# Two masked deformable convolution layers followed by row and column attention

A Trainium2 kernel in raw Bass, and a series of changes to it. Each change is traced through the code, then its result is given.

Eight images are handled as four pairs: for each pair `convolve` runs two deformable layers and the convolutions after them, and `attend` runs the attention parts. PE multiplies into two PSUM rings, `work` and `att`, and sums the taps in `ysum`; ACT and DVE empty the rings and compute weights and activations, Pool pads images and takes differences, and the sync engine loads `x` and stores `out`. `run` does `convolve(0)`, then in a loop mixes the parts of `attend(n)` into `convolve(n + 1)`, and ends with the last `attend`. Order comes from counting semaphores: a `Signal` gives the count for pair `i` and step `k`, with one extra when primed, and a `Ring` gives `filled` and `may_fill` for its slots. DVE also flags offsets beyond `REACH` in `wide` and posts `reach_flag`.

## The inputs

The reference program's inputs, by name, type and shape:

~~~text
x: float32 [8, 64, 24, 24]
L0_conv_w_off: float32 [27, 64, 3, 3]
L0_conv_b_off: float32 [27]
L0_conv_w_dcn: float32 [64, 64, 3, 3]
L0_conv_b_dcn: float32 [64]
L0_conv_gamma: float32 [64]
L0_conv_beta: float32 [64]
L0_conv_running_mean: float32 [64]
L0_conv_running_var: float32 [64]
L1_conv_w_off: float32 [27, 64, 3, 3]
L1_conv_b_off: float32 [27]
L1_conv_w_conv: float32 [64, 64, 3, 3]
L1_conv_b_conv: float32 [64]
L1_conv_gamma: float32 [64]
L1_conv_beta: float32 [64]
L1_conv_run_mean: float32 [64]
L1_conv_run_var: float32 [64]
L2_conv_w1: float32 [64, 64, 3, 3]
L2_conv_w2: float32 [64, 64, 3, 3]
L2_conv_w_mask: float32 [1, 64, 1, 1]
L2_conv_b_mask: float32 [1]
L3_conv_w_q_right: float32 [1, 64]
L3_conv_w_v_right: float32 [32, 64]
L3_conv_w_up: float32 [64, 32]
L3_conv_b_up: float32 [64]
L3_conv_w_q_left: float32 [32, 64]
L3_conv_w_v_left: float32 [32, 64]
L3_conv_cr_wq: float32 [8, 64]
L3_conv_cr_bq: float32 [8]
L3_conv_cr_wk: float32 [8, 64]
L3_conv_cr_bk: float32 [8]
L3_conv_cr_wv: float32 [64, 64]
L3_conv_cr_bv: float32 [64]
L3_conv_gamma: float32 [1]
~~~

## The kernel

This version passes the check below. Parts that the changes do not touch are left out, as marked.

~~~python
import itertools
from contextlib import ExitStack
import numpy as np
from concourse import bass, mybir
ALU = mybir.AluOpType
ACT = mybir.ActivationFunctionType
AX = mybir.AxisListType.X
F32 = mybir.dt.float32
F16 = mybir.dt.float16
B, C, H, W = 8, 64, 24, 24
HW = H * W
PAIRS = B // 2
HP, WP = H + 2, W + 2
HALF = HW // 2
HR = H // 2
TAPS = 9
EPS = 1e-5
SIDE = 8
NT = H // SIDE
TILES = NT * NT
SCALE16 = 1024.0
REACH = (2, 1)
REACH_MARGIN = 0.01
GUARD = 8
G = 4
NG = H // G
GP = G * W
CQ = 8
CM = 32
MASKED = -1e30
OFFSET_MAX = 1024.0
LOGIT_MIN = -80.0
LOGIT_MAX = 3e38
MASK_SCALE = 16384.0
GRID_SCALE = 32.0
FIRST = ("woff", "bn", "boff", "grid", "bup", "selp", "bounds", "part")
def row_window(l, ky, cy):
    shift = ky - 1
    first = max(0, cy * SIDE - REACH[l] - shift)
    last = min(H, cy * SIDE + SIDE + REACH[l] - shift)
    return first, last
def row_windows(l, ky):
    return [row_window(l, ky, cy) for cy in range(NT)]
def n_rows(l):
    return H + 4 * REACH[l]
def width(l):
    return SIDE + 2 * REACH[l]
def column(l, kx, cx):
    c0 = cx * SIDE - REACH[l] - (kx - 1)
    return c0, max(0, c0), min(W, c0 + width(l))
class Signal:
    def __init__(self, nc, ctx, name, per_pair, primed=False):
        self.sem = ctx.enter_context(nc.semaphore(name))
        self.per_pair = per_pair
        self.primed = int(primed)
    def __call__(self, i, k):
        assert 1 - self.primed <= k <= self.per_pair, k
        return self.sem, i * self.per_pair + (k + self.primed)
class Ring:
    def __init__(self, nc, ctx, name, tiles, items, fills=lambda item: 1):
        n = len(tiles)
        self.tiles = tiles
# ... lines 63 to 72 left out
    def tile(self, item):
        return self.tiles[self.place[item][0]]
    def filled(self, i, item):
        slot, n = self.place[item]
        return self.full[slot](i, n)
    def emptied(self, i, item):
        signal, k = self.read[item]
        return signal(i, k)
    def may_fill(self, i, item):
        if self.before[item] is None:
            return self.read[self.last[self.place[item][0]]][0](i, 0)
        return self.emptied(i, self.before[item])
    def full_sem(self, item):
        return self.full[self.place[item][0]].sem
WIDE_BATCHES = 2 * (9 + 9 + TAPS * NT)
PARTS = [(name,) for name in ("pool", "theta", "pixel", "ctx", "scale")]
PARTS += [(name, x) for x in range(3) for name in ("qkv", "energy", "exp", "log", "lse", "gap", "turn", "out", "mix")]
Z_ACT = (0, 1, 2, 5)
Z_DVE = tuple(t for t in range(TILES) if t not in Z_ACT)
PREPARE = """z0 z1 exp z2 log y0 mask | x0 z3 m0 x1 m1 | reach z4 y1 x2 m2 | z5 y2 z6 | z7 z8 |""".split()
BARS = PREPARE.count("|")
STEPS_PER_LAYER = 1 + BARS + TAPS
PART_STEP = [n * 2 * STEPS_PER_LAYER // len(PARTS) for n in range(len(PARTS))]
def preparation(between, l, kinds):
    step = l * STEPS_PER_LAYER
    for item in PREPARE:
        if item == "|":
            step += 1
            between(step)
        elif item in kinds:
            yield item, 0
        elif item[1:].isdigit() and item[0] in kinds:
            yield item[0], int(item[1:])
def step_tap(l, k):
    return l * STEPS_PER_LAYER + 1 + BARS + k
def parts_at(step):
    return [part for part, at in zip(PARTS, PART_STEP) if at == step]
def build(nc, a, out):
    ctx = ExitStack()
    with ctx:
        def sb(name, shape, dt=F32):
            return ctx.enter_context(nc.sbuf_tensor(name, shape, dt))
        primed = []
        def sig(name, per_pair, reused=False):
            signal = Signal(nc, ctx, name, per_pair, primed=reused)
            if reused:
                primed.append(signal)
            return signal
        work_t = [ctx.enter_context(nc.psum_tensor(f"work{s}_ps", [128, 2, 512], F32)) for s in range(2)]
        att_t = [ctx.enter_context(nc.psum_tensor(f"att{s}_ps", [128, 512], F32)) for s in range(2)]
        ysum = ctx.enter_context(nc.psum_tensor("ysum", [128, 2, 512], F32))
# ... lines 124 to 173 left out
        first_loaded = ctx.enter_context(nc.semaphore("offset_consts_loaded"))
        loaded = ctx.enter_context(nc.semaphore("consts_loaded"))
        s_border = ctx.enter_context(nc.semaphore("first_border_set"))
        other_borders = ctx.enter_context(nc.semaphore("borders_set"))
        s_bn = ctx.enter_context(nc.semaphore("bn_step"))
# ... lines 179 to 197 left out
        wide_full = ctx.enter_context(nc.semaphore("wide_full"))
        wide_read = ctx.enter_context(nc.semaphore("wide_read"))
# ... lines 200 to 304 left out
        NMX, SUM, RCP, XS, XR, CTX, SE, SA, SR, XM, XA, AVG, U, BUPN = 0, 2, 4, 6, 7, 8, 9, 10, 11, 12, 13, 14, 15, 16
        def rows(buf, r0, r1):
            return buf[:, r0 + 1:r1 + 1, 1:W + 1]
        def halves(buf):
            return buf.rearrange("p (b n) -> p b n", b=2)
        def by_image(buf, s):
            return buf[:].rearrange("p g (d s) v -> p (g d) s v", s=2)[:, :, s, :]
        def grid3(buf):
            return buf.rearrange("p (h w) -> p h w", w=W)
        def in_tiles(buf):
            return buf.rearrange("p (c x h w) -> p c h x w", c=NT, x=NT, h=SIDE)
        def by_tile(buf):
            return buf[:, 1:H + 1, 1:W + 1].rearrange("p (c h) (x w) -> p c h x w", c=NT, x=NT)
        def at(view, start, dims):
            return bass.AP(view.tensor, view.offset + start, [view.ap[0]] + [list(d) for d in dims])
        def y_summed(i, l):
            return prod_used(i, l * TAPS * 8)
# ... lines 322 to 332 left out
        def load_x(sp, i):
            for s in range(2):
                for j in range(2):
                    sp.dma_start(xd[0][j * C:(j + 1) * C, s, :], a["x"][i, s * C:(s + 1) * C]).then_inc(x_loaded.sem, 16)
        @block.sync
        def _(sp):
            for signal in primed:
                sp.sem_inc(signal.sem, 1)
            load_x(sp, 0)
            for n in FIRST:
                sp.dma_start(const[n][:], a[n]).then_inc(first_loaded, 16)
            for n, t in const.items():
                if n not in FIRST:
                    sp.dma_start(t[:], a[n]).then_inc(loaded, 16)
            with sp.Fori(0, PAIRS - 1) as n:
                sp.wait_ge(*x1_padded(n, 4))
                load_x(sp, n + 1)
                sp.wait_ge(*a_ready(n, 3))
                sp.dma_start(out[n], ares[2][:]).then_inc(stored.sem, 16)
            sp.wait_ge(*a_ready(PAIRS - 1, 3))
            sp.dma_start(out[PAIRS - 1], ares[2][:]).then_inc(stored.sem, 16)
            sp.wait_ge(*stored(PAIRS - 1, 16))
        def run(eng, convolve, attend):
            convolve(0, lambda step: None)
            with eng.Fori(0, PAIRS - 1) as n:
                def between(step):
                    for part in parts_at(step):
                        attend(n, *part)
                convolve(n + 1, between)
            for part in PARTS:
                attend(PAIRS - 1, *part)
        def z_copy(i, eng, copy, signal, l, t):
            item = ("z", l, t)
            eng.wait_ge(*work.filled(i, item))
            copy(zt[:, t, :].rearrange("p (j n) -> p j n", j=2),
                 work.tile(item)[:, :, 0:HALF]).then_inc(signal.sem, 1)
        def y_view(tile, l, ky):
            return tile[0:96, :, 0:n_y(l, ky) // 2]
        def n_y(l, ky):
            return sum(e - f for f, e in row_windows(l, ky)) * W
        def n_x(l):
            return NT * H * width(l)
        def two(buf, n):
            return buf[:, 0:n].rearrange("p (b n) -> p b n", b=2)
        @block.gpsimd
        def _(pool):
            nc.gpsimd.memset(xpad[0][:], 0.0).then_inc(s_border, 1)
            pool.wait_ge(s_border, 1)
            def copy(dst, src):
                nc.gpsimd.nop(nofuse=True)
                return nc.gpsimd.tensor_copy(dst, src)
            def convolve(i, between):
                pool.wait_ge(*x_loaded(i, 64))
                pool.wait_ge(*y_summed(i, 0))
                for s in range(2):
                    copy(by_tile(xpad[0][s * C:(s + 1) * C]),
                         in_tiles(xd[0][s * C:(s + 1) * C, s, :])).then_inc(x_padded.sem, 1)
                pool.wait_ge(*x_padded(i, 2))
                pool.wait_ge(loaded, 16 * n_const)
                for l in range(2):
                    if l == 1:
                        pool.wait_ge(*x1_padded(i, 4))
                        for s in range(2):
                            copy(in_tiles(xd[1][s * C:(s + 1) * C, s, :]),
                                 by_tile(xpad[1][s * C:(s + 1) * C])).then_inc(xd1_ready.sem, 1)
                        pool.wait_ge(*xd1_ready(i, 2))
                    between(l * STEPS_PER_LAYER)
                    for kind, t in preparation(between, l, "ym"):
                        k = l * 3 + t
                        if kind == "y":
                            n, hat, hat16 = n_y(l, t), hatf_y[k % 2], haty[t]
                            pool.wait_ge(*haty_f(i, k + 1))
                        else:
                            n, hat, hat16 = n_x(l), hatf_x[k % 2], hatx[t]
                            pool.wait_ge(*hatx_hi(i, k + 1))
                        nc.gpsimd.tensor_tensor(hat16[0:96, 0:n], hat[:, 0:n], hat16[0:96, 0:n],
                                                ALU.subtract).then_inc((haty_done if kind == "y" else hatx_done).sem, 1)
                    for k in range(TAPS):
                        between(step_tap(l, k))
            def attend(i, part, x=0):
                if part == "qkv":
                    pool.wait_ge(*xt_ready(i, max(2, x + 1)))
                    if x:
                        pool.wait_ge(*v_ready(i, 4 * x))
                    copy(xcol.rearrange("p (w h) -> p h w", h=H), grid3(xt[x][:])).then_inc(xcol_ready.sem, 1)
                if part == "log":
                    pool.wait_ge(*p_norm(i, x + 1))
                    if x:
                        pool.wait_ge(*att.filled(i, ("p", x - 1, 1, 2)))
                    else:
                        pool.wait_ge(*a_ready(i, 0))
                    p_b = by_image(pr, 1).unsqueeze(2).broadcast_to([GP, 2 * NG, G, W])
                    k_b = const["blk"][:].unsqueeze(1).broadcast_to([GP, 2 * NG, G, W])
                    nc.gpsimd.tensor_tensor(pb[:, 1], p_b, k_b, ALU.mult).then_inc(pb_ready[1].sem, 1)
            run(pool, convolve, attend)
        @block.scalar
        def _(act):
            act.wait_ge(s_bn, 1)
            nc.scalar.activation(bnw[:, :, 1], bnw[:, :, 0], ACT.Sqrt).then_inc(s_bn, 1)
            act.wait_ge(s_bn, 8)
            act.wait_ge(other_borders, 14)
            nc.scalar.preload_act_table_set("natural_log_exp_and_others")
            act.wait_ge(loaded, 16 * n_const)
            def convolve(i, between):
                for l in range(2):
                    act.wait_ge(*y_summed(i, l))
                    between(l * STEPS_PER_LAYER)
                    for kind, t in preparation(between, l, ("z", "y", "x", "exp", "mask")):
                        k = l * 3 + t
                        if kind == "z":
                            if t in Z_ACT:
                                z_copy(i, act, nc.scalar.copy, z_act, l, t)
                        if kind == "exp":
                            act.wait_ge(*coords_cut(i, l + 1))
                            nc.scalar.activation(msk[64:96, :], coords[64:96, :], ACT.Abs).then_inc(mask_step.sem, 1)
                            act.wait_ge(*mask_step(i, 3 * l + 1))
                            nc.scalar.activation(msk[64:96, :], msk[64:96, :], ACT.Exp, scale=-1.0).then_inc(mask_step.sem, 1)
                            act.wait_ge(*mask_step(i, 3 * l + 2))
                            nc.scalar.activation(msk[64:96, :], msk[64:96, :], ACT.Ln, bias=1.0).then_inc(mask_step.sem, 1)
                        if kind == "mask":
                            act.wait_ge(*mask_log(i, l + 1))
                            nc.scalar.activation(coords[64:96, :], msk[64:96, :], ACT.Exp).then_inc(mask_ready.sem, 1)
                        if kind == "y":
                            hat = hatf_y[k % 2]
                            n = n_y(l, t)
                            act.wait_ge(*work.filled(i, ("y", l, t)))
                            act.wait_ge(*haty_done(i, max(0, k - 1)))
                            nc.scalar.activation(two(hat, n), y_view(work.tile(("y", l, t)), l, t), ACT.Abs).then_inc(dist_y.sem, 1)
                            act.wait_ge(*dist_y(i, k + 1))
                            nc.scalar.activation(haty[t][0:96, 0:n], hat[:, 0:n], ACT.Relu, bias=part[:, 2:3],
                                                 scale=part[:, 1:2]).then_inc(haty_hi.sem, 1)
                            act.wait_ge(*haty_hi(i, k + 1))
                            nc.scalar.activation(hat[:, 0:n], hat[:, 0:n], ACT.Relu, bias=unit[:, 0:1],
                                                 scale=-SCALE16).then_inc(haty_f.sem, 1)
                        if kind == "x":
                            hat = hatf_x[k % 2]
                            n = n_x(l)
                            act.wait_ge(*work.filled(i, ("x", l, t)))
                            act.wait_ge(*hatx_done(i, max(0, k - 1)))
                            nc.scalar.activation(two(hat, n), work.tile(("x", l, t))[0:96, :, 0:n // 2],
                                                 ACT.Abs).then_inc(dist_x.sem, 1)
                            act.wait_ge(*dist_x(i, k + 1))
                            nc.scalar.activation(hat[:, 0:n], hat[:, 0:n], ACT.Relu, bias=unit[:, 0:1],
                                                 scale=-SCALE16).then_inc(hatx_f.sem, 1)
                    for k in range(TAPS):
                        item = ("hx", l, k)
                        n = n_x(l)
                        act.wait_ge(*work.filled(i, item))
                        act.wait_ge(*prod_ready(i, (l * TAPS + max(0, k - 2)) * NT))
                        nc.scalar.copy(hx[k % 3][:, 0:n].rearrange("p (x h n) -> p h x n", x=NT, h=2),
                                       work.tile(item)[:, :, 0:n // 2].rearrange("p h (x n) -> p h x n", x=NT)).then_inc(hx_ready.sem, 1)
                        between(step_tap(l, k))
                    act.wait_ge(*y_summed(i, l + 1))
                    for j in range(2):
                        for s in range(2):
                            own = slice(s * C, (s + 1) * C)
                            dst = (xpad[1][own, 1 + j * HR:1 + (j + 1) * HR, 1:W + 1] if l == 0 else
                                   grid3(relu1)[own, j * HR:(j + 1) * HR, :])
                            nc.scalar.activation(dst, grid3(ysum[j * C:(j + 1) * C, s, 0:HALF]), ACT.Relu,
                                                 bias=bnw[own, l, 3:4], scale=bnw[own, l, 2:3]).then_inc((x1_padded, y_read)[l].sem, 1)
            def softmax_exp(i, n, name):
                for h in range(2):
                    item = (name, h)
                    act.wait_ge(*att.filled(i, item))
                    nc.scalar.copy(pl[n][:, h * HALF:(h + 1) * HALF], att.tile(item)[:, 0:HALF]).then_inc(pl_ready[n].sem, 1)
# ... lines 498 to 500 left out
            def attend(i, part, x=0):
                if part == "pool":
                    softmax_exp(i, 0, "pool_logits")
                if part == "pixel":
                    softmax_exp(i, 1, "pixel_logits")
                if part == "scale":
                    act.wait_ge(*att.filled(i, ("scale",)))
                    nc.scalar.activation(small[:, SE:SE + 1], att.tile(("scale",))[:, 0:1], ACT.Exp,
                                         bias=small[:, BUPN:BUPN + 1], scale=-1.0).then_inc(sc_exp.sem, 1)
                    act.wait_ge(*pp_ready(i, 1))
                    nc.scalar.activation(pl[1][:], pl[1][:], ACT.Exp, scale=-1.0).then_inc(pp_step.sem, 1)
                    act.wait_ge(*pp_step(i, 1))
                    nc.scalar.activation(pl[1][:], pl[1][:], ACT.Ln, bias=1.0).then_inc(pp_step.sem, 1)
                    act.wait_ge(*pp_step(i, 2))
                    nc.scalar.activation(pl[1][:], pl[1][:], ACT.Exp, scale=-1.0).then_inc(pp_gate.sem, 1)
                if part == "qkv":
                    act.wait_ge(*att.filled(i, ("k", x)))
                    nc.scalar.activation(kraw[:], att.tile(("k", x))[:, 0:NG * W],
                                         ACT.Identity, bias=const["bk"][:, 0:1]).then_inc(k_raw.sem, 1)
                    for d in range(2):
                        for h in range(2):
                            item = ("v", x, d, h)
                            act.wait_ge(*att.filled(i, item))
                            nc.scalar.copy(vs[:, d, 3 * h:3 * h + 3, :],
                                           att.tile(item)[0:GP, 0:384].rearrange("p (g c) -> p g c", g=3)).then_inc(v_ready.sem, 1)
                if part == "energy":
                    act.wait_ge(*e_sub(i, x + 1))
                    nc.scalar.activation(pr[:], es[:], ACT.Exp).then_inc(p_exp.sem, 1)
                if part == "exp":
                    act.wait_ge(*p_sum(i, x + 1))
                    nc.scalar.activation(st[:, 2, :], st[:, 1, :], ACT.Ln).then_inc(s_log.sem, 1)
                if part == "gap":
                    act.wait_ge(*d_ready(i, 2 * x + 2))
                    if x == 0:
                        act.wait_ge(*stored(i, 0))
                    nc.scalar.activation(share[:], gap[:], ACT.Abs).then_inc(g_step.sem, 1)
                    act.wait_ge(*g_step(i, 3 * x + 1))
                    nc.scalar.activation(share[:], share[:], ACT.Exp, scale=-1.0).then_inc(g_step.sem, 1)
                    act.wait_ge(*g_step(i, 3 * x + 2))
                    nc.scalar.activation(share[:], share[:], ACT.Ln, bias=1.0).then_inc(g_step.sem, 1)
                if part == "turn":
                    for j in range(3):
                        item = ("p", x, 1, j)
                        act.wait_ge(*att.filled(i, item))
                        nc.scalar.copy(pt[:, 1, 4 * j:4 * j + 4, :],
                                       att.tile(item)[0:GP, 0:384].rearrange("p (g c) -> p g c", g=4)).then_inc(pt_ready[1].sem, 1)
                if part == "out":
                    act.wait_ge(*g_log(i, x + 1))
                    nc.scalar.activation(share[:], share[:], ACT.Exp).then_inc(g_ready.sem, 1)
                    for d in range(2):
                        for h in range(2):
                            item = ("o", x, d, h)
                            src = att.tile(item)[:, 0:HALF]
                            dst = ow[d][:, h * HALF:(h + 1) * HALF]
                            if d == 1:
                                src = src.rearrange("p (w h) -> p h w", h=H)
                                dst = grid3(ow[1][:])[:, :, h * (W // 2):(h + 1) * (W // 2)]
                            act.wait_ge(*att.filled(i, item))
                            nc.scalar.activation(dst, src, ACT.Identity, bias=const["bv"][:, 0:1]).then_inc(o_ready.sem, 1)
            run(act, convolve, attend)
        @block.vector
        def _(dve):
            def w(pair):
                dve.wait_ge(*pair)
# ... lines 565 to 568 left out
            dve.wait_ge(first_loaded, 16 * n_first)
            v.tensor_scalar(bnw[:, :, 0], bn[:, :, 4], EPS, None, ALU.add).then_inc(s_bn, 1)
            dve.wait_ge(s_bn, 2)
            v.reciprocal(bnw[:, :, 0], bnw[:, :, 1]).then_inc(s_bn, 1)
# ... lines 573 to 579 left out
            v.tensor_tensor(bnw[:, :, 3], bnw[:, :, 1], bn[:, :, 2], ALU.add).then_inc(s_bn, 1)
            v.tensor_scalar(small[:, BUPN:BUPN + 1], const["bup"][:], -1.0, None, ALU.mult).then_inc(s_bn, 1)
            v.memset(reach[:], 0.0).then_inc(s_bn, 1)
            dve.wait_ge(s_bn, 9)
            dve.wait_ge(other_borders, 14)
            wide_runs = dve.alloc_register("wide_runs_dve")
            dve.reg_mov(wide_runs, 0)
            def multiply(i, l, k, cy):
# ... lines 588 to 592 left out
                return v.tensor_tensor(out_view,
                                       at(work.tile(("hy", l, k))[:, bank, :], first + column(l, kx, 0)[0],
                                          [(SIDE, NT), (W, r1 - r0), (1, n)]),
                                       at(hx[k % 3][:], r0 * n, [(H * n, NT), (n, r1 - r0), (1, n)]), ALU.mult)
            def wide_hat(tile, hat, hat16, times=None):
                v.tensor_copy(hat, tile)
                v.drain()
# ... lines 600 to 611 left out
            def convolve_wide(i, l):
# ... lines 613 to 617 left out
                for h in range(2):
# ... lines 619 to 623 left out
                    for k, c in itertools.product(range(3), range(NT)):
                        batch += 1
                        w((wide_full, runs * WIDE_BATCHES + batch))
                        wide_hat(work_t[0][0:96, 0, 0:HALF], hatf_x[0][:, 0:HALF],
                                 hatx[k][0:96, c * HALF:(c + 1) * HALF], work_t[0][0:96, 1, 0:HALF]).then_inc(wide_read, 1)
                    for k, cy in itertools.product(range(TAPS), range(NT)):
                        batch += 1
# ... lines 631 to 639 left out
            def convolve(i, between):
                for l in range(2):
# ... lines 642 to 648 left out
                    v.scalar_tensor_tensor(out=coords[:].rearrange("p (b n) -> p b n", b=2),
                                           in0=work.tile(item)[0:96, :, 0:HALF], scalar=boff[:, l:l + 1],
# ... lines 651 to 663 left out
                    for kind, t in preparation(between, l, ("z", "m", "log", "mask", "reach")):
                        if kind == "z" and t in Z_DVE:
                            z_copy(i, dve, v.tensor_copy, z_dve, l, t)
                        if kind == "reach":
                            v.tensor_reduce(reach[:, 0, 2:3], coords[0:64, :], AX, ALU.max, apply_absolute_value=True).then_inc(reach_rows.sem, 1)
                            w(reach_rows(i, l + 1))
                            v.tensor_copy(reach[0:32, 0, 1:2], reach[32:64, 0, 2:3]).then_inc(reach_moved.sem, 1)
                            w(reach_moved(i, l + 1))
                            v.tensor_tensor(reach[0:32, 0, 0:1], reach[0:32, 0, 1:2], reach[0:32, 0, 2:3], ALU.max).then_inc(reach_both.sem, 1)
                            w(reach_both(i, l + 1))
                            v.transpose(reach[0:32, 1, :], reach[0:32, 0, :]).then_inc(reach_turned.sem, 1)
                            w(reach_turned(i, l + 1))
                            v.tensor_reduce(reach[0:1, 0, 3:4], reach[0:1, 1, :], AX, ALU.max).then_inc(reach_max.sem, 1)
                            w(reach_max(i, l + 1))
                            v.tensor_scalar(wide[0:1, l:l + 1], reach[0:1, 0, 3:4], REACH[l] - REACH_MARGIN, None, ALU.is_gt).then_inc(reach_flag.sem, 1)
                        if kind == "log":
                            w(mask_step(i, 3 * l + 3))
# ... lines 681 to 690 left out
                        if kind == "m":
# ... lines 692 to 697 left out
                            v.tensor_tensor(two(hat, n), work.tile(item)[0:96, :, 0:n // 2], two(hat, n),
                                            ALU.mult).then_inc(hatx_m.sem, 1)
                            w(hatx_m(i, k + 1))
                            v.tensor_scalar(hatx[t][0:96, 0:n], hat[:, 0:n], part[:, 0:1], None, ALU.mult).then_inc(hatx_hi.sem, 1)
                    w((loaded, 16 * n_const))
                    w(reach_flag(i, l + 1))
# ... lines 704 to 729 left out
                v.tensor_scalar(halves(lgt), work.tile(("gate",))[:, :, 0:HALF], const["bm"][:, 0:1], None,
# ... lines 731 to 745 left out
                for h in range(2):
                    w(work.filled(i, ("conv1",)) if h else first_half(i, 3))
                    v.scalar_tensor_tensor(out=rows(hpad, h * HR, (h + 1) * HR),
                                           in0=grid3(work.tile(("conv1",))[:, h, 0:HALF]), scalar=0.0,
# ... lines 750 to 752 left out
                for h in range(2):
                    w(work.filled(i, ("conv2",)) if h else first_half(i, 4))
                    v.scalar_tensor_tensor(out=grid3(c2[:, h * HALF:(h + 1) * HALF]),
                                           in0=grid3(work.tile(("conv2",))[:, h, 0:HALF]), scalar=0.0,
# ... lines 757 to 765 left out
                w(xm_sum(i, 1))
                v.tensor_scalar(small[:, XA:XA + 1], small[:, XM:XM + 1], 1.0 / HW, None, ALU.mult).then_inc(xm_ready.sem, 1)
            def softmax_max(i, n):
                w(pl_ready[n](i, 2))
                v.tensor_reduce(small[:, NMX + n:NMX + n + 1], pl[n][:], AX, ALU.max, negate=True).then_inc(pl_max[n].sem, 1)
            def attend(i, part, x=0):
                if part == "pool":
                    softmax_max(i, 0)
                    w(att.filled(i, ("avg",)))
                    v.tensor_copy(small[0:2 * CM, AVG:AVG + 1], att.tile(("avg",))[0:2 * CM, 0:1]).then_inc(avg_ready.sem, 1)
                if part == "theta":
                    w(att.filled(i, ("theta",)))
                    v.tensor_copy(small[:, U:U + 1], att.tile(("theta",))[:, 0:1]).then_inc(u_ready.sem, 1)
                    w(u_ready(i, 1))
                    v.tensor_scalar(ublk[:], const["oneb"][:], small[:, U:U + 1], None, ALU.mult).then_inc(ublk_ready.sem, 1)
                if part == "pixel":
                    w(pl_exp[0](i, 1))
# ... lines 783 to 790 left out
                if part == "ctx":
                    w(att.filled(i, ("ctx",)))
                    v.tensor_copy(small[0:2 * CM, CTX:CTX + 1], att.tile(("ctx",))[0:2 * CM, 0:1]).then_inc(ctx_ready.sem, 1)
                    w(pl_exp[1](i, 1))
                    v.reciprocal(small[:, RCP + 1:RCP + 2], small[:, SUM + 1:SUM + 2]).then_inc(pl_rcp[1].sem, 1)
                    w(pl_rcp[1](i, 1))
                    v.tensor_scalar(pl[1][:], pl[1][:], small[:, RCP + 1:RCP + 2], None, ALU.mult).then_inc(pp_ready.sem, 1)
                if part == "scale":
                    w(sc_exp(i, 1))
                    v.tensor_scalar(small[:, SA:SA + 1], small[:, SE:SE + 1], 1.0, None, ALU.add).then_inc(sc_add.sem, 1)
                    w(sc_add(i, 1))
                    v.reciprocal(small[:, SR:SR + 1], small[:, SA:SA + 1]).then_inc(sc_ready.sem, 1)
                    w(sc_ready(i, 1))
                    v.tensor_scalar(xt[0][:], x3[:], small[:, SR:SR + 1], None, ALU.mult).then_inc(xt_ready.sem, 1)
                    w(pp_gate(i, 1))
                    v.tensor_tensor(xt[1][:], x3[:], pl[1][:], ALU.mult).then_inc(xt_ready.sem, 1)
                if part == "qkv":
                    for h in range(2):
                        item = ("q", x, h)
                        w(att.filled(i, item))
                        v.tensor_tensor(qs[:, 3 * h:3 * h + 3, :],
                                        att.tile(item)[:, 0:HALF].rearrange("p (g n) -> p g n", g=3),
# ... lines 813 to 820 left out
                if part == "energy":
                    for h in range(2):
                        item = ("e", x, h)
                        w(att.filled(i, item))
                        v.tensor_tensor(es[:, 3 * h:3 * h + 3].rearrange("p g b v -> p g (b v)"),
                                        att.tile(item)[0:GP, 0:HALF].rearrange("p (g n) -> p g n", g=3),
# ... lines 827 to 837 left out
                if part == "log":
# ... lines 839 to 844 left out
                    v.tensor_tensor(pb[:, 0], by_image(pr, 0).unsqueeze(2).broadcast_to([GP, 2 * NG, G, W]),
                                    const["blk"][:].unsqueeze(1).broadcast_to([GP, 2 * NG, G, W]),
                                    ALU.mult).then_inc(pb_ready[0].sem, 1)
                if part == "lse":
                    w(att.filled(i, ("lse", x)))
                    v.tensor_tensor(lset[0:4 * NG], att.tile(("lse", x))[0:4 * NG, 0:GP].unsqueeze(1).broadcast_to([4 * NG, NG, GP]),
                                    const["gblk"][:].unsqueeze(2).broadcast_to([4 * NG, NG, GP]), ALU.mult).then_inc(lset_ready.sem, 1)
                if part == "gap":
                    for h in range(2):
                        item = ("d", x, h)
                        w(att.filled(i, item))
                        v.tensor_copy(gap[:, h * HALF:(h + 1) * HALF], att.tile(item)[:, 0:HALF]).then_inc(d_ready.sem, 1)
                if part == "turn":
                    for j in range(3):
                        item = ("p", x, 0, j)
                        w(att.filled(i, item))
                        v.tensor_copy(pt[:, 0, 4 * j:4 * j + 4, :],
                                      att.tile(item)[0:GP, 0:384].rearrange("p (g c) -> p g c", g=4)).then_inc(pt_ready[0].sem, 1)
# ... lines 863 to 865 left out
                if part == "mix":
# ... lines 867 to 876 left out
                    if x == 1:
                        w(a_ready(i, 2))
                        v.tensor_tensor(xt[2][:], ares[0][:], ares[1][:], ALU.add).then_inc(xt_ready.sem, 1)
            run(dve, convolve, attend)
        @block.tensor
        def _(pe):
            mm = nc.tensor.matmul
            def w(pair):
                pe.wait_ge(*pair)
            w((other_borders, 14))
            w((first_loaded, 16 * n_first))
            for tile in work_t:
                for b in range(2):
                    mm(tile[:, b, :], zero16[:, 0:128], zero16[:], start=True, stop=True)
            wide_runs = pe.alloc_register("wide_runs_pe")
            pe.reg_mov(wide_runs, 0)
            def conv(i, item, weights, src, m, inputs):
                w(work.may_fill(i, item))
                for h in range(2):
                    w(inputs[h])
                    for k in range(TAPS):
                        r = k // 3 + h * HR
                        last = mm(work.tile(item)[0:m, h, 0:HALF], weights[:, k, :],
# ... lines 900 to 903 left out
            def spread_x(i, l, k):
                item = ("hx", l, k)
                ky, kx = divmod(k, 3)
                n = n_x(l) // 2
                w(hatx_done(i, l * 3 + kx + 1))
                w(work.may_fill(i, item))
                for h in range(2):
                    last = mm(work.tile(item)[:, h, 0:n], selx[:, ky, :], hatx[kx][:, h * n:(h + 1) * n], start=True, stop=True)
                last.then_inc(work.full_sem(item), 1)
            def spread_y(i, l, k, cys):
# ... lines 914 to 919 left out
                for cy in cys:
# ... lines 921 to 924 left out
                    last = mm(work.tile(item)[:, bank, c0:c0 + n], sely[:, kx, :], haty[ky][:, first:first + n],
                              start=True, stop=True, skip_group_check=True)
                last.then_inc(work.full_sem(item) if 1 in cys else hy_first.sem, 1)
            def add_up(l, k, cys):
# ... lines 929 to 933 left out
                for cx in range(NT):
                    c0, ca, cb = column(l, kx, cx)
                    for cy, j, a0, a1 in jobs:
                        r0, r1 = row_window(l, ky, cy)
                        for s in range(2):
# ... lines 939 to 944 left out
                            if cx == NT - 1:
                                last.then_inc(prod_used.sem, 1)
            def select(first, n):
                return at(selp[first:128, n, :], 0, [(1, 128)])
            def keep_busy(i, item, n):
                w(work.may_fill(i, item))
                for _ in range(n):
                    mm(work.tile(item)[:, 0, :], zero16[:, 0:128], zero16[:], start=True, stop=True)
            def convolve_wide(i, l):
                runs = pe.snap(wide_runs)
                batch = 0
                w(hx_ready(i, (l + 1) * TAPS))
                def coordinates(tile, select, src, first, h):
                    return mm(tile, select, src[first:128, GUARD + h * HALF:GUARD + (h + 1) * HALF], start=True, stop=True)
                for h in range(2):
                    for k, c in itertools.product(range(3), range(NT)):
                        if batch:
                            w((wide_read, runs * WIDE_BATCHES + batch))
                        coordinates(work_t[0][0:96, 0, 0:HALF], selp[:, 3 * k + c, :], off16, 0, h).then_inc(wide_full, 1)
                        batch += 1
                    for k, c in itertools.product(range(3), range(NT)):
                        w((wide_read, runs * WIDE_BATCHES + batch))
                        coordinates(work_t[0][0:96, 0, 0:HALF], selp[:, 9 + 3 * k + c, :], off16, 0, h)
                        coordinates(work_t[0][0:96, 1, 0:HALF], selp[64:128, 18 + k, :], mask16, 64, h).then_inc(wide_full, 1)
                        batch += 1
                    for k, cy in itertools.product(range(TAPS), range(NT)):
# ... lines 971 to 989 left out
            def convolve(i, between):
                for l in range(2):
# ... lines 992 to 995 left out
                    if l == 0:
                        w((loaded, 16 * n_const))
                    between(l * STEPS_PER_LAYER)
                    hint = pe.mark_branch_hint_location()
                    for kind, t in preparation(between, l, "zyxm"):
                        item = (kind, l, t)
                        tile = work.tile(item)
                        if kind == "z":
                            if t == 0:
                                if l == 0:
                                    w(x_loaded(i, 64))
                                else:
                                    w(xd1_ready(i, 2))
                                    w(xd1_moved(i, 2))
                            keep_busy(i, item, 1)
                            for s in range(2):
                                for j in range(2):
                                    own = slice(j * C, (j + 1) * C)
                                    pixels = xd[l][own, s, t * SIDE * SIDE:(t + 1) * SIDE * SIDE]
                                    mm(tile[s * C:(s + 1) * C, j, 0:HALF], pixels, wdcn[own, l, j * HALF:(j + 1) * HALF],
                                       start=True, stop=True).then_inc(work.full_sem(item), 1)
                            continue
                        keep_busy(i, item, 1)
                        if kind == "y":
                            w(coords_ready(i, l + 1))
                            first, half = 0, n_y(l, t) // 2
                            for cy, (r0, r1) in enumerate(row_windows(l, t)):
                                end = first + (r1 - r0) * W
                                for b in range(2):
                                    f, e = max(first, b * half), min(end, (b + 1) * half)
                                    if f < e:
                                        p0 = GUARD + r0 * W + f - first
                                        last = mm(tile[:, b, f - b * half:e - b * half], select(0, 3 * t + cy),
                                                  off16[:, p0:p0 + e - f], start=True, stop=True, skip_group_check=True)
                                first = end
                        if kind == "x":
                            w(coords_ready(i, l + 1))
                            n = HR * width(l)
                            for h in range(2):
                                for cx in range(NT):
                                    last = mm(tile[:, h, cx * n:(cx + 1) * n], select(0, 9 + 3 * t + cx),
                                              at(off16[:], GUARD + h * HALF + column(l, t, cx)[0], [(W, HR), (1, width(l))]),
                                              start=True, stop=True, skip_group_check=True)
                        if kind == "m":
                            w(mask_lo(i, l + 1))
                            for h in range(2):
                                last = mm(tile[:, h, 0:n_x(l) // 2], select(64, 18 + t),
                                          at(mask16[64:128, :], GUARD + h * HALF + column(l, t, 0)[0],
                                             [(SIDE, NT), (W, HR), (1, width(l))]), start=True, stop=True)
                        last.then_inc(work.full_sem(item), 1)
                    if l == 0:
                        w(y_read(i, 0))
                    else:
                        w(x1_padded(i, 4))
                    for s in range(2):
                        mm(ysum[:, s, 0:HALF], zero16[:, 0:128], zero16[:, 0:HALF], start=True, stop=True)
                    spread_x(i, l, 0)
                    keep_busy(i, ("hy", l, 0), 6)
                    w(haty_done(i, l * 3 + 3))
                    w(z_act(i, (l + 1) * len(Z_ACT)))
# ... lines 1056 to 1090 left out
                for h in range(2):
                    last = mm(work.tile(("gate",))[:, h, 0:HALF], const["wm"][:],
# ... lines 1093 to 1096 left out
            def one(i, item, lhsT, rhs, m):
                w(att.may_fill(i, item))
                mm(att.tile(item)[0:m, 0:rhs.shape[-1]], lhsT, rhs, start=True, stop=True).then_inc(att.full_sem(item), 1)
            def attend(i, part, x=0):
# ... lines 1101 to 1119 left out
                if part == "qkv":
# ... lines 1121 to 1124 left out
                    for h in range(2):
                        item = ("q", x, h)
                        w(att.may_fill(i, item))
                        for r in range(G):
                            for d in range(2):
                                dst = att.tile(item)[64 * d:64 * d + 64, 0:HALF].rearrange("p (g r n) -> p g r n", g=3, r=G)
# ... lines 1131 to 1135 left out
                    for r in range(G):
                        for d in range(2):
                            last = mm(att.tile(item)[64 * d:64 * d + 64, 0:NG * W].rearrange("p (g n) -> p g n", g=NG),
# ... lines 1139 to 1142 left out
                    for d, h in dh:
                        item = ("v", x, d, h)
                        w(att.may_fill(i, item))
                        for g in range(3):
                            last = mm(att.tile(item)[0:GP, g * 128:(g + 1) * 128], (src, xcol)[d][:, (3 * h + g) * GP:(3 * h + g + 1) * GP], const["wv"][:],
                                      start=True, stop=True, skip_group_check=True)
                        last.then_inc(att.full_sem(item), 1)
                if part == "energy":
                    w(q_ready(i, 2 * x + 2))
                    w(k_ready(i, x + 1))
                    for h in range(2):
                        item = ("e", x, h)
                        w(att.may_fill(i, item))
                        for g in range(3):
                            last = mm(att.tile(item)[0:GP, g * 4 * W:(g + 1) * 4 * W], qs[:, 3 * h + g, :],
                                      ks[:, 3 * h + g].rearrange("p b v -> p (b v)"), start=True, stop=True, skip_group_check=True)
                        last.then_inc(att.full_sem(item), 1)
                if part == "lse":
# ... lines 1161 to 1163 left out
                    nc.tensor.transpose(att.tile(item)[0:4 * NG, 0:GP], st[:, 3, :], const["ident"][:]).then_inc(att.full_sem(item), 1)
                if part == "gap":
                    w(lset_ready(i, x + 1))
                    for h in range(2):
                        item = ("d", x, h)
                        w(att.may_fill(i, item))
                        sums = att.tile(item)[:, 0:HALF]
# ... lines 1171 to 1176 left out
                if part == "turn":
                    for s in range(2):
                        w(pb_ready[s](i, x + 1))
                        for j in range(3):
                            item = ("p", x, s, j)
                            w(att.may_fill(i, item))
                            for q in range(4):
                                last = nc.tensor.transpose(att.tile(item)[0:GP, q * GP:(q + 1) * GP],
                                                           pb[:, s, 4 * j + q].rearrange("p r v -> p (r v)"), const["ident"][:])
                            last.then_inc(att.full_sem(item), 1)
                if part == "out":
# ... lines 1188 to 1190 left out
                    for d, h in dh:
                        item = ("o", x, d, h)
                        w(att.may_fill(i, item))
                        for g in range(3):
                            for s in range(2):
                                j = 3 * h + g
                                last = mm(att.tile(item)[s * C:(s + 1) * C, g * GP:(g + 1) * GP],
# ... lines 1198 to 1201 left out
def diagonal(blocks, rows, cols):
    out = np.zeros((2 * rows,) + blocks.shape[1:-1] + (2 * cols,), np.float32)
    out[:rows, ..., :cols] = blocks
    out[rows:, ..., cols:] = blocks
    return out
def twice(v):
    return np.concatenate([v, v])[:, None]
# ... lines 1209 to 1227 left out
def rows128(v):
    return np.concatenate([v, np.zeros((128 - v.shape[0],) + v.shape[1:], v.dtype)])
# ... lines 1230 to 1281 left out
def kernel(**inputs):
# ... lines 1283 to 1285 left out
    def norm(l, names):
        return np.stack([np.concatenate([p[f"L{l}_conv_{n}"]] * 2) for n in names], axis=1)
    def spread(v):
        return diagonal(np.broadcast_to(v.reshape(C, 1), (C, C)), C, C)
# ... lines 1290 to 1294 left out
    arrays = {
# ... lines 1296 to 1308 left out
        "bq": np.tile(bq.reshape(2 * G * CQ, GP), (2, 1)), "bk": np.tile(p["L3_conv_cr_bk"], 4 * G)[:, None],
# ... lines 1310 to 1315 left out
    args = {n: nc.dram_tensor(n, v.shape, mybir.dt.from_np(v.dtype), kind="ExternalInput").ap() for n, v in arrays.items()}
    out = nc.dram_tensor("out", (PAIRS, 2 * C, HW), F32, kind="ExternalOutput").ap()
# ... lines 1318 to 1321 left out
~~~

## The check

Each version is built for the chip and then run in the instruction-level simulator with its race detector on. The run must end, and the outputs must be finite and agree with the reference within bounds. A version can fail by a data race (a PSUM bank conflict among them), a semaphore race, a deadlock, NaN or inf, wrong values, a read of memory that it has not written, or a refusal by the build. The simulator fills memory that was never written with NaN and refuses most reads of bytes that still belong to an earlier tile.

## Change 1, to the kernel above

~~~diff
--- before.py
+++ after.py
@@ -89,7 +89,7 @@
 PARTS += [(name, x) for x in range(3) for name in ("qkv", "energy", "exp", "log", "lse", "gap", "turn", "out", "mix")]
 Z_ACT = (0, 1, 2, 5)
 Z_DVE = tuple(t for t in range(TILES) if t not in Z_ACT)
-PREPARE = """z0 z1 exp z2 log y0 mask | x0 z3 m0 x1 m1 | reach z4 y1 x2 m2 | z5 y2 z6 | z7 z8 |""".split()
+PREPARE = """z0 z1 exp z2 log y0 mask | x0 z3 m0 x1 m1 | z4 y1 x2 m2 | z5 y2 z6 | z7 z8 reach |""".split()
 BARS = PREPARE.count("|")
 STEPS_PER_LAYER = 1 + BARS + TAPS
 PART_STEP = [n * 2 * STEPS_PER_LAYER // len(PARTS) for n in range(len(PARTS))]
@@ -885,7 +885,7 @@
                 pe.wait_ge(*pair)
             w((other_borders, 14))
             w((first_loaded, 16 * n_first))
-            for tile in work_t:
+            for tile in work_t + [ysum]:
                 for b in range(2):
                     mm(tile[:, b, :], zero16[:, 0:128], zero16[:], start=True, stop=True)
             wide_runs = pe.alloc_register("wide_runs_pe")
~~~

The change moves `reach` in `PREPARE` from the start of the third group to just after `z8`, and adds `ysum` to the tensors that the PE fills with zero matmuls at start-up. Two things are to be checked: whether every wait on `reach_flag` comes after work that the vector engine can finish without it, and whether the start-up writes to `ysum` precede all its other uses.

The first of the six DVE instructions under `if kind == "reach":` reads `coords[0:64, :]`, which `scalar_tensor_tensor` writes ahead of the preparation loop. Between them DVE waits on `reach_rows`, `reach_moved`, `reach_both`, `reach_turned` and `reach_max`, all posted by DVE. The printed `w(reach_flag(i, l + 1))` stands below the loop. PE's z, y, x and m branches wait on slots, `x_loaded`, `xd1_ready`, `xd1_moved`, `coords_ready` and `mask_lo`. So z8 is filled without the flag, and the flag follows z8. `PREPARE` keeps five bars.

`ysum` is `[128, 2, 512]` fp32, two banks beside four of `work_t` and two of `att_t`: eight in all. The two added matmuls fill one bank each, post no semaphore, and read `zero16` behind `w((other_borders, 14))`. They stand before PE's `convolve`, and the Trainium skill's page "TensorE: Matmul & The Clock Gate" states that matmuls start and complete in program order. PE's later `start=True` matmul rewrites columns 0 to 287 with zeros. ACT reads `ysum` behind `y_summed(i, l + 1)`, first a count of 73: one primed, 72 from PE.

Verdict: it passes the check.

Result: the version passed the check.

## Change 2, to the kernel above

~~~diff
--- before.py
+++ after.py
@@ -1015,7 +1015,7 @@
                                     mm(tile[s * C:(s + 1) * C, j, 0:HALF], pixels, wdcn[own, l, j * HALF:(j + 1) * HALF],
                                        start=True, stop=True).then_inc(work.full_sem(item), 1)
                             continue
-                        keep_busy(i, item, 1)
+                        w(work.may_fill(i, item))
                         if kind == "y":
                             w(coords_ready(i, l + 1))
                             first, half = 0, n_y(l, t) // 2
@@ -1025,7 +1025,7 @@
                                     f, e = max(first, b * half), min(end, (b + 1) * half)
                                     if f < e:
                                         p0 = GUARD + r0 * W + f - first
-                                        last = mm(tile[:, b, f - b * half:e - b * half], select(0, 3 * t + cy),
+                                        last = mm(tile[0:96, b, f - b * half:e - b * half], selp[:, 3 * t + cy, :],
                                                   off16[:, p0:p0 + e - f], start=True, stop=True, skip_group_check=True)
                                 first = end
                         if kind == "x":
@@ -1033,7 +1033,7 @@
                             n = HR * width(l)
                             for h in range(2):
                                 for cx in range(NT):
-                                    last = mm(tile[:, h, cx * n:(cx + 1) * n], select(0, 9 + 3 * t + cx),
+                                    last = mm(tile[0:96, h, cx * n:(cx + 1) * n], selp[:, 9 + 3 * t + cx, :],
                                               at(off16[:], GUARD + h * HALF + column(l, t, cx)[0], [(W, HR), (1, width(l))]),
                                               start=True, stop=True, skip_group_check=True)
                         if kind == "m":
~~~

The change replaces `keep_busy` with a bare `may_fill` wait before the y, x and m matmuls, and narrows the y and x matmuls to 96 output partitions with weights `selp[:, n, :]`. Two things are to be checked: whether `selp[:, n, :]` supplies the weights that partitions 0 to 95 need, and whether every later read of the `work` tiles finds written, finite values.

A matmul computes `lhsT.T @ rhs`, so output partition p takes column p of the weights. `select(0, n)` starts at `selp[0:128, n, :]` and runs 128 elements along the row. `selp[:, n, :]` has the same start, and `convolve_wide` pairs that form with `work_t[0][0:96, 0, 0:HALF]`, so it is 96 columns wide. Partitions 0 to 95 get identical weights; only those of partitions 96 to 127 go.

ACT reads y through `tile[0:96, :, 0:n_y(l, ky) // 2]` and x as `[0:96, :, 0:n // 2]`; DVE reads m as `[0:96, :, 0:n // 2]`. In layer 0 x writes three spans of 144, the 432 columns read per bank, and y fills 768 contiguous columns, 384 per bank; layer 1 gives 360 and 336. The z matmuls write all 128 partitions that `z_copy` reads. `keep_busy` touched bank 0 alone, while the start-up loop `for tile in work_t:` zeroes all 512 columns of every bank. An `hy` read offset by `column(l, kx, 0)[0]` therefore meets written, finite data. The slot wait itself stays.

Verdict: it passes the check.

Result: the version passed the check.

## Change 3, to the kernel above

~~~diff
--- before.py
+++ after.py
@@ -353,14 +353,10 @@
             sp.dma_start(out[PAIRS - 1], ares[2][:]).then_inc(stored.sem, 16)
             sp.wait_ge(*stored(PAIRS - 1, 16))
         def run(eng, convolve, attend):
-            convolve(0, lambda step: None)
-            with eng.Fori(0, PAIRS - 1) as n:
-                def between(step):
-                    for part in parts_at(step):
-                        attend(n, *part)
-                convolve(n + 1, between)
-            for part in PARTS:
-                attend(PAIRS - 1, *part)
+            with eng.Fori(0, PAIRS) as n:
+                convolve(n, lambda step: None)
+                for part in PARTS:
+                    attend(n, *part)
         def z_copy(i, eng, copy, signal, l, t):
             item = ("z", l, t)
             eng.wait_ge(*work.filled(i, item))
@@ -424,6 +420,7 @@
                     p_b = by_image(pr, 1).unsqueeze(2).broadcast_to([GP, 2 * NG, G, W])
                     k_b = const["blk"][:].unsqueeze(1).broadcast_to([GP, 2 * NG, G, W])
                     nc.gpsimd.tensor_tensor(pb[:, 1], p_b, k_b, ALU.mult).then_inc(pb_ready[1].sem, 1)
+                    pool.wait_ge(*pb_ready[1](i, x + 1))
             run(pool, convolve, attend)
         @block.scalar
         def _(act):
~~~

The change makes `run` execute `convolve(n)` and then all of `attend(n)` in one loop over the pairs, without interleaving, and makes Pool wait on its own `pb_ready[1]`. Two things are to be checked: whether the engines' waits, the sync engine's loop included, form no cycle in the new order, and whether buffers such as `x3` and `small` stay ordered between `attend(n)` and `convolve(n + 1)`.

`Signal.__call__` asserts `k <= self.per_pair`, so a wait for pair n asks for no later pair's increments, and its `k = 0` form asks for pair n - 1's, or the priming. Every engine but SP goes through `convolve(n)` and then `PARTS` in one order. SP loads pair n + 1 behind `x1_padded(n, 4)`, which ACT posts in `convolve(n)`, and stores behind `a_ready(n, 3)`. ACT's `stored(i, 0)` needs only the store of pair n - 1. Pool's new wait is for the multiply it has just issued. No circle closes.

DVE's two products in "scale" read `x3` and post `xt_ready`, which Pool's "qkv" awaits before the multiply that PE's "turn" needs; DVE passes `sc_exp` in "scale" after ACT's use of `small`. In "turn" with x = 2 it waits for `("p", x, 0, j)`, filled by PE after everything PE issued for "pool" to "scale". The Trainium skill's TensorE page states that matmuls complete in program order, so those reads are over before DVE writes `small[:, XA:XA + 1]` in `convolve(n + 1)`. Pool's wait also finishes the multiply on every Q7 core before the copies into `xpad[0]`, whose second half starts at partition 64.

Verdict: it passes the check.

Result: the version passed the check.

## Change 4, on top of change 3

~~~diff
--- before.py
+++ after.py
@@ -420,7 +420,6 @@
                     p_b = by_image(pr, 1).unsqueeze(2).broadcast_to([GP, 2 * NG, G, W])
                     k_b = const["blk"][:].unsqueeze(1).broadcast_to([GP, 2 * NG, G, W])
                     nc.gpsimd.tensor_tensor(pb[:, 1], p_b, k_b, ALU.mult).then_inc(pb_ready[1].sem, 1)
-                    pool.wait_ge(*pb_ready[1](i, x + 1))
             run(pool, convolve, attend)
         @block.scalar
         def _(act):
~~~

The change removes Pool's wait on `pb_ready[1]` after the multiply that writes `pb[:, 1]`. Two things are to be checked: whether every later read or overwrite of `pb[:, 1]`, on any engine, is ordered after that multiply by other waits, and whether its read of `pr` is complete before the scalar engine's next `Exp` writes `pr`.

PE passes `w(pb_ready[s](i, x + 1))` before its transposes read `pb`, and Pool's next "log" overwrites `pb[:, 1]` behind `att.filled(i, ("p", x - 1, 1, 2))` or `a_ready(i, 0)`. ACT's "turn" waits for `("p", x, 1, j)`, filled after `pb_ready[1]`, and precedes ACT's next `Exp` into `pr`. Both places hold.

The third is Pool's own next work. After "log" with x = 2 come the two copies from `xd[0]` in `convolve(n + 1)`, behind `x_loaded(i, 64)` and `y_summed(i, 0)`. SP loads after `x1_padded(n, 4)`, and the sums are PE's for pair n; both belong to `convolve(n)`, before the multiply.

The Trainium skill's "GPSIMD Engine Reference" states that each Q7 core starts the next instruction as soon as its own 16-partition share is done, without the others. The multiply spans `GP` = 96 partitions from partition 0, so its fifth share, core 4's, reads 64 to 79 of `pr` and `blk`. The s = 1 copy starts at partition 64, and the detector counts shares from there, so core 0 takes 64 to 79 of `xd[0]`. Core 0 can arrive while core 4 still reads: two unsynchronised cores on the same SBUF partitions, a race.

Verdict: it fails with a data race.

Result: the version failed with a data race.

~~~text
RaceCondition: Serialization hazard (Pool instruction with Q7 core 4 reading SBUF partitions 64-79 then Pool instruction with Q7 core 0 reading SBUF partitions 64-79): the earlier instruction is Pool instruction #28 and engine Pool is only synchronized with Pool instructions through #27 when the current instruction issues; two Q7 cores both reading, or both writing, the same 16 SBUF partitions at the same time can corrupt data and hang the Pool engine (seen on trn2 hardware). Make the Pool engine wait for the earlier instruction's completion before it issues the current one.
Earlier instruction:
[cut]
~~~
